# Reordering the ramp-up windows of a five-layer GRU graph pipeline, with earlier state moves through DRAM

A Trainium2 kernel in raw Bass, reviewed for correctness before it was run.

## The reference

~~~python
import numpy as np
import jax
import jax.numpy as jnp
def _softmax(x, axis=-1):
    return jax.nn.softmax(x, axis=axis)
def _gelu(x):
    return jax.nn.gelu(x, approximate=True)
def _silu(x):
    return jax.nn.silu(x)
def _sigmoid(x):
    return jax.nn.sigmoid(x)
def _layernorm(x, axis=-1, eps=1e-05):
    m = jnp.mean(x, axis=axis, keepdims=True)
    v = jnp.var(x, axis=axis, keepdims=True)
    return (x - m) / jnp.sqrt(v + eps)
def _scatter_add(tgt, idx, src, axis=0):
    return tgt.at[idx].add(src)
def _segment_sum(src, seg, n):
    return jax.ops.segment_sum(src, seg, n)
kernel_name = 'mk_adj_resnorm_d2_adj_r2_c70108'
def setup_inputs(seed: int=0):
    np.random.seed(seed)
    _w = jnp.asarray
    def _rec_inputs():
        import jax
        import jax.numpy as jnp
        _gk = jax.random.key(seed)
        x = 7.22e-05 + 1 * jax.random.normal(jax.random.fold_in(_gk, 1), (16, 512, 128), jnp.float32)
        _w = (1.0 + jnp.arange(512, dtype=jnp.float32)) ** (-0.5)
        _w = _w / _w.mean()
        _pij = jnp.clip(0.015625 * _w[:, None] * _w[None, :], 0.0, 1.0)
        _a = jax.random.uniform(jax.random.fold_in(_gk, 2), (16, 512, 512)) < _pij
        _a = jnp.logical_or(_a, jnp.swapaxes(_a, -1, -2))
        _a = jnp.logical_or(_a, jnp.eye(512, dtype=bool))
        _af = _a.astype(jnp.float32)
        _af = _af * jax.random.uniform(jax.random.fold_in(_gk, 3), (16, 512, 512), jnp.float32, 0.05, 1)
        adj = _af
        _nm = jnp.ones((16, 512), dtype=bool)
        nodemask = jnp.where(_nm, 1.0, 0.0).astype(jnp.float32)
        return (x, adj, nodemask)
    x, adj, nodemask = _rec_inputs()
    def _L0_gnn_setup():
        import jax, jax.numpy as jnp
        import numpy as np
        B, N, F_IN, F_OUT = (32, 512, 128, 128)
        EPS = 1e-08
        key = jax.random.key(seed)
        k1, k2, k3 = jax.random.split(key, 3)
        x = jax.random.normal(k1, (B, N, F_IN), dtype=jnp.float32)
        adj = jax.random.uniform(k2, (B, N, N), dtype=jnp.float32)
        fan_in, fan_out = (2 * F_IN, F_OUT)
        limit = float(np.sqrt(6.0 / (fan_in + fan_out)))
        weight = jax.random.uniform(k3, (2 * F_IN, F_OUT), minval=-limit, maxval=limit, dtype=jnp.float32)
        bias = jnp.zeros((F_OUT,), dtype=jnp.float32)
        return {'x': x, 'adj': adj, 'weight': weight, 'bias': bias}
    _L0_gnn_all = _L0_gnn_setup()
    _L0_gnn_in = {k: v for k, v in _L0_gnn_all.items() if k in ('weight', 'bias')}
    del _L0_gnn_all
    def _L1_gnn_setup():
        import jax, jax.numpy as jnp
        import numpy as np
        B, N, D, C, L = (64, 256, 128, 128, 5)
        EDGE_P = 0.02
        def _gru_cell(m, h, w_ih, w_hh, b_ih, b_hh):
            gi = m @ w_ih.T + b_ih
            gh = h @ w_hh.T + b_hh
            i_r, i_z, i_n = jnp.split(gi, 3, axis=-1)
            h_r, h_z, h_n = jnp.split(gh, 3, axis=-1)
            r = jax.nn.sigmoid(i_r + h_r)
            z = jax.nn.sigmoid(i_z + h_z)
            n = jnp.tanh(i_n + r * h_n)
            return (1.0 - z) * n + z * h
        key = jax.random.key(seed)
        ks = jax.random.split(key, 8)
        x = jax.random.normal(ks[0], (B, N, D), dtype=jnp.float32)
        adj = (jax.random.uniform(ks[1], (B, N, N)) < EDGE_P).astype(jnp.float32)
        mask = jnp.ones((B, N), dtype=jnp.float32)
        s = 1.0 / np.sqrt(C).astype(np.float32)
        weight = jax.random.uniform(ks[2], (L, C, C), minval=-s, maxval=s, dtype=jnp.float32)
        w_ih = jax.random.uniform(ks[3], (3 * C, C), minval=-s, maxval=s, dtype=jnp.float32)
        w_hh = jax.random.uniform(ks[4], (3 * C, C), minval=-s, maxval=s, dtype=jnp.float32)
        b_ih = jax.random.uniform(ks[5], (3 * C,), minval=-s, maxval=s, dtype=jnp.float32)
        b_hh = jax.random.uniform(ks[6], (3 * C,), minval=-s, maxval=s, dtype=jnp.float32)
        return dict(x=x, adj=adj, mask=mask, weight=weight, w_ih=w_ih, w_hh=w_hh, b_ih=b_ih, b_hh=b_hh)
    _L1_gnn_all = _L1_gnn_setup()
    _L1_gnn_in = {k: v for k, v in _L1_gnn_all.items() if k in ('weight', 'w_ih', 'w_hh', 'b_ih', 'b_hh')}
    del _L1_gnn_all
    return {'x': x, 'adj': adj, 'nodemask': nodemask, 'L0_gnn_weight': _L0_gnn_in['weight'], 'L0_gnn_bias': _L0_gnn_in['bias'], 'L1_gnn_weight': _L1_gnn_in['weight'], 'L1_gnn_w_ih': _L1_gnn_in['w_ih'], 'L1_gnn_w_hh': _L1_gnn_in['w_hh'], 'L1_gnn_b_ih': _L1_gnn_in['b_ih'], 'L1_gnn_b_hh': _L1_gnn_in['b_hh']}
def reference(x, adj, nodemask, L0_gnn_weight, L0_gnn_bias, L1_gnn_weight, L1_gnn_w_ih, L1_gnn_w_hh, L1_gnn_b_ih, L1_gnn_b_hh):
    import jax
    import jax.numpy as jnp
    def _L0_gnn_ref(x, adj, weight, bias):
        import jax, jax.numpy as jnp
        import numpy as np
        B, N, F_IN, F_OUT = (32, 512, 128, 128)
        EPS = 1e-08
        adj_norm = adj / (jnp.sum(adj, axis=-1, keepdims=True) + EPS)
        h_neigh = jnp.einsum('bnm,bmf->bnf', adj_norm, x)
        h_concat = jnp.concatenate([x, h_neigh], axis=-1)
        h = jnp.einsum('bnk,ko->bno', h_concat, weight) + bias
        return jax.nn.relu(h)
    def _L1_gnn_ref(x, adj, mask, weight, w_ih, w_hh, b_ih, b_hh):
        import jax, jax.numpy as jnp
        import numpy as np
        B, N, D, C, L = (64, 256, 128, 128, 5)
        EDGE_P = 0.02
        def _gru_cell(m, h, w_ih, w_hh, b_ih, b_hh):
            gi = m @ w_ih.T + b_ih
            gh = h @ w_hh.T + b_hh
            i_r, i_z, i_n = jnp.split(gi, 3, axis=-1)
            h_r, h_z, h_n = jnp.split(gh, 3, axis=-1)
            r = jax.nn.sigmoid(i_r + h_r)
            z = jax.nn.sigmoid(i_z + h_z)
            n = jnp.tanh(i_n + r * h_n)
            return (1.0 - z) * n + z * h
        A = (adj != 0).astype(x.dtype)
        h = x
        for l in range(weight.shape[0]):
            m = jnp.einsum('bnd,de->bne', h, weight[l])
            agg = jnp.einsum('bij,bid->bjd', A, m)
            h = _gru_cell(agg, h, w_ih, w_hh, b_ih, b_hh)
        return h * mask[..., None]
    x = _layernorm(x + _L0_gnn_ref(x, adj, L0_gnn_weight, L0_gnn_bias), axis=-1)
    x = _layernorm(x + _L1_gnn_ref(x, adj, nodemask, L1_gnn_weight, L1_gnn_w_ih, L1_gnn_w_hh, L1_gnn_b_ih, L1_gnn_b_hh), axis=-1)
    return x
_drawn_inputs = setup_inputs
def setup_inputs(seed=0):
    import zlib
    import numpy as np
    out = dict(_drawn_inputs(seed))
    spreads = {'L0_gnn_bias': (0.0, 0.1)}
    factors = {}
    for name, (base, spread) in spreads.items():
        noise = np.random.default_rng([zlib.crc32(name.encode()), seed]).standard_normal(out[name].shape)
        drawn = base * np.exp(spread * noise) if base else spread * noise
        out[name] = jnp.asarray(drawn.astype(out[name].dtype))
    for name, factor in factors.items():
        out[name] = (out[name] * factor).astype(out[name].dtype)
    return out
~~~

## The kernel before

This version passed the check below.

Parts that the change does not touch are left out, as marked.

~~~python
from contextlib import ExitStack
import concourse.bass as bass
from concourse import mybir
ALU = mybir.AluOpType
ACT = mybir.ActivationFunctionType
F32 = mybir.dt.float32
F32R = mybir.dt.float32r
P = 128
LAYERS = 5
LN_EPS = 1e-5
ROW_EPS = 1e-8
UNITS = ((0, 0), (3, 4), (2, 3), (1, 2), (0, 1))
SLOTS = len(UNITS)
FIRST_WINDOWS = (((0, 0), None, None, None, (0, 1)),
                 ((0, 0), (1, 2), (0, 1), None, (1, 3)),
                 ((0, 0), (1, 2), None, None, (0, 1)))
LAST_WINDOWS = (((3, 4), (1, 2), None, None, None),
                ((3, 3), (2, 3), (3, 4), None, None),
                (None, (3, 4), None, None, None))
def units_of(batches, n):
    if 0 <= n < 3:
        return FIRST_WINDOWS[n]
    if batches <= n < batches + 3:
        return LAST_WINDOWS[n - batches]
    return tuple(u if 0 <= n - u[0] < batches else None for u in UNITS)
def place(batches, batch, layer):
    for n in range(batch, batch + 4):
        if (n - batch, layer) in units_of(batches, n):
            return n, units_of(batches, n).index((n - batch, layer))
def is_moved(batches, n, slot):
    return 3 <= n < batches and slot > 0
def moved_states(batches, n, slot):
    if n < 3:
        return sum(at <= (n, slot) for at in ((2, 0), (2, 2)))
    return 2 + SLOTS * (n - 3) + slot + 1
def count(batches, n, slot, layers, turned_only=False):
    return sum(
        unit is not None and unit[1] in layers and not (turned_only and is_moved(batches, m, s))
        for m in range(0, n + 1)
        for s, unit in enumerate(units_of(batches, m))
        if m < n or s < slot
    )
class Window:
    def __init__(self, batches, first, trip=None):
        self.batches, self.first, self.trip = batches, first, trip
    def value(self, of_number):
        start = of_number(self.first)
        if self.trip is None:
            return start
        return self.trip * (of_number(self.first + 1) - start) + start
    def batch(self, back):
        return self.value(lambda n: n - back)
    def unit(self, slot):
        return units_of(self.batches, self.first)[slot]
    def unit_before(self, slot):
        if self.first == 1 and slot >= 3:
            return self.unit(2) if slot == 4 else None
        if slot == 0:
            return units_of(self.batches, self.first - 1)[SLOTS - 1]
        return self.unit(slot - 1)
    def home(self, slot):
        back, layer = self.unit(slot)
        return self.home_of(self.first - back, layer)
    def home_made(self, slot):
        back, layer = self.unit_before(slot)
        return self.home_of(self.first - (slot == 0) - back, layer + 1)
    def home_of(self, batch, layer):
        return LAYERS - 1 - layer if batch == self.batches - 1 and layer in (3, 4) else layer
    def next_turned(self, slot):
        if self.first == self.batches and slot > 0:
            return (Window(self.batches, self.first + 1), 0) if slot == 1 else None
        if self.first == self.batches + 1 and slot == 2:
            return Window(self.batches, self.first + 1), 1
        if self.first == self.batches + 2 or self.next_moved(slot):
            return None
        if self.first == 1 and slot in (2, 3):
            return (self, 4) if slot == 2 else None
        after = (self, slot + 1) if slot + 1 < SLOTS else (Window(self.batches, self.first + 1, self.trip), 0)
        unit = after[0].unit(after[1])
        return after if unit and unit[1] > 0 else None
    def next_moved(self, slot):
        return slot + 1 < SLOTS and is_moved(self.batches, self.first, slot + 1)
    def moves(self, slot):
        if self.first == 2:
            return slot in (0, 2)
        return 3 <= self.first < self.batches - 1 or self.first == self.batches - 1 and slot < 3
    def moved(self, slot):
        return self.value(lambda n: moved_states(self.batches, n, slot))
    def rows(self, each):
        return self.value(lambda n: each * (n - 2))
    def end_slot(self):
        return 2 if self.first == self.batches + 1 else 1
    def idles(self):
        return self.first == self.batches + 2
    def prepares(self):
        return -1 <= self.first < self.batches - 1
    def finishes(self):
        return 4 <= self.first < self.batches + 4
    def ends_by_rows(self):
        return self.finishes() and self.first <= self.batches
    def ramps(self):
        return self.first < 2
    def leads(self):
        return self.first < 1
    def makes_parts(self):
        return self.prepares() and self.first > 0
    def loads(self):
        return -1 <= self.first < self.batches - 2
    def units(self, slot, layers=range(LAYERS)):
        return self.value(lambda n: count(self.batches, n, slot, layers))
    def carried(self, slot):
        return self.units(slot, range(LAYERS - 1))
    def turned(self, slot):
        return self.units(slot, range(1, LAYERS))
    def turned_here(self, slot):
        return self.value(lambda n: count(self.batches, n, slot, range(1, LAYERS), True))
    def until_made(self, slot, layers=range(LAYERS)):
        def up_to(n):
            back, layer = units_of(self.batches, n)[slot]
            m, s = place(self.batches, n - back, layer - 1)
            return count(self.batches, m, s + 1, layers)
        return self.value(up_to)
    def prepared(self, each, k):
        return self.value(lambda n: each * (n + 1) + k)
    def young(self, each, k):
        return self.value(lambda n: each * n + k)
    def finished(self, each, k):
        return self.value(lambda n: each * (n - 4) + k)
    def freed(self, each=1):
        return self.value(lambda n: each * (n - 3))
    def last_layers(self):
        def up_to(n):
            m, s = place(self.batches, n - 4, LAYERS - 1)
            return count(self.batches, m, s + 1, range(LAYERS))
        return self.value(up_to)
def program(nc, x, xt, adj, adjt, mask, w0, b0, wlt, wiht, whht, gru_b, out):
    B, N, D = x.shape
    C = N // P
    G = 3
    assert D == P and N == 512 and wlt.shape[0] == LAYERS and B >= 6
    with ExitStack() as ctx:
        def sb(name, shape, dtype=F32):
            return ctx.enter_context(nc.sbuf_tensor(name, shape, dtype))
        def bank(name):
            return ctx.enter_context(nc.psum_tensor(name, [P, 512], F32))
        def sem(name):
            return ctx.enter_context(nc.semaphore(name))
# ... lines 148 to 172 left out
        RING, KEPT = 4, 5
        WARM = 11
# ... lines 175 to 212 left out
        SQ = 32
        Q = P // SQ
        KINDS = range(1, LAYERS + 1)
        blocks = sb("blocks", [P, Q, C, SQ])
        passage = {k: nc.dram_tensor(f"passage{k}", [P, N], F32, kind="Internal").ap() for k in KINDS}
        rows = {k: sb(f"rows{k}", [P, Q, C, SQ]) for k in KINDS}
        ps_tok = bank("ps_tok")
        ps_hn, ps_r, ps_z, ps_in = bank("ps_hn"), bank("ps_r"), bank("ps_z"), bank("ps_in")
# ... lines 221 to 273 left out
        s_tok_hi = sem("s_tok_hi")
        s_tok_lo = sem("s_tok_lo")
        s_agg = sem("s_agg")
        s_agg_hi = sem("s_agg_hi")
# ... lines 278 to 292 left out
        s_passed = sem("s_passed")
        s_rows = {k: sem(f"s_rows{k}") for k in KINDS}
        s_last = sem("s_last")
        s_end_read = sem("s_end_read")
# ... lines 297 to 307 left out
            with eng.Fori(0, B - 5) as trip:
                window(Window(B, 4, trip))
            for n in range(B - 1, B + 4):
                window(Window(B, n))
        def before_candidate(w, slot):
            return (w.first, slot) in ((1, 4), (2, 0))
        def tokens(tile):
            return tile[:].rearrange("p (c f j) -> p c f j", c=C, f=Q)
        def rows_by_tokens(k):
            return rows[k][:].rearrange("p f c j -> p c f j")
        def turned_bank(w):
            return ps_b[1] if w.leads() else ps_tok
        product_bank = (ps_tok, ps_hn, ps_r, ps_z, ps_in)
        block = ctx.enter_context(nc.Block())
        @block.sync
        def _(sp):
            def load_xt(b):
                sp.dma_start(xt_in[:], xt[b]).then_inc(s_xt_in, 16)
            def load_adjt(b):
                sp.dma_start(adjt_in[:], adjt[b].rearrange("(c p) m -> p c m", p=P)).then_inc(s_adjt_in, 16)
            def load_x(b):
                sp.dma_start(x_in[:], x[b].rearrange("(c p) d -> p c d", p=P)).then_inc(s_x_in, 16)
            def load_adj(b):
                sp.dma_start(adj_in[:], adj[b].rearrange("(c p) m -> p c m", p=P)).then_inc(s_adj_in, 16)
            sp.sem_inc(s_stored, 16)
            for half in range(2):
                ts = slice(half * 2 * P, (half + 1) * 2 * P)
                sp.dma_start(xt_in[:, ts], xt[0][:, ts]).then_inc(s_first_xt[half], 16)
            for j in range(C):
                sp.dma_start(adjt_in[:, j, :], adjt[0][j * P:(j + 1) * P, :]).then_inc(s_first_adjt[j], 16)
            sp.dma_start(bias0[:], b0.partition_broadcast(P)).then_inc(s_bias0, 16)
            for c in range(C):
                sp.dma_start(adj_in[:, c, :], adj[0][c * P:(c + 1) * P, :]).then_inc(s_first_adj[c], 16)
            sp.sem_inc(s_xt_in, 16)
            sp.sem_inc(s_adjt_in, 2 * 16)
            sp.sem_inc(s_adj_in, 2 * 16)
            sp.dma_start(wih_t[:], wiht).then_inc(s_weights, 16)
            sp.dma_start(wl_t[:], wlt.rearrange("l p d -> p l d")).then_inc(s_weights, 16)
            load_x(0)
            sp.dma_start(whh_t[:], whht).then_inc(s_whh_in, 16)
            sp.wait_ge(s_xt_lo, 1)
            load_xt(1)
            sp.dma_start(gru_bias[:], gru_b).then_inc(s_small, 16)
            sp.dma_start(mask_cols[:], mask).then_inc(s_small, 16)
            sp.dma_start(second_adjt[:], adjt[1].rearrange("(c p) m -> p c m", p=P)).then_inc(s_second_adjt, 16)
            sp.dma_start(second_adj[:], adj[1].rearrange("(c p) m -> p c m", p=P)).then_inc(s_second_adj, 16)
            sp.wait_ge(s_pre1, 1)
            load_x(1)
            def pass_on(w, slot):
                k = w.unit_before(slot)[1] + 1
                sp.wait_ge(s_blocks, w.moved(slot))
                sp.dma_start(passage[k][:], blocks[:].rearrange("p q c j -> p (q c j)")).then_inc(s_passed, 16)
                sp.wait_ge(s_passed, w.value(lambda n: 16 * moved_states(B, n, slot)))
                for q in range(Q):
                    sp.dma_start(rows[k][q * SQ:(q + 1) * SQ, :, :, :].rearrange("i f c j -> i f (c j)"),
                                 passage[k].rearrange("(f i) (q m) -> i f q m", f=Q, q=Q)[:, :, q, :]
                                 ).then_inc(s_rows[k], 16)
            def window(w):
                b = w.batch(-2) if w.loads() else None
                if w.moves(0):
                    pass_on(w, 0)
                if w.loads():
                    sp.wait_ge(s_xt_lo, w.prepared(1, 1))
                    load_xt(b)
                if w.moves(1):
                    pass_on(w, 1)
                if w.loads():
                    sp.wait_ge(s_adjt_lo, w.prepared(C, C) if w.first > 0 else C)
                    load_adjt(b)
                if w.moves(2):
                    pass_on(w, 2)
                if w.finishes():
                    sp.wait_ge(s_out, w.finished(1, 1))
                    y = x1 if w.first == B + 3 else y_out
                    sp.dma_start(out[w.batch(4)].rearrange("(c p) d -> p c d", p=P), y[:]).then_inc(s_stored, 16)
                if w.moves(3):
                    pass_on(w, 3)
                if w.loads():
                    sp.wait_ge(s_pre1, w.prepared(1, 1))
                    load_x(b)
                    sp.wait_ge(s_row_sum, w.prepared(C, C) if w.first > 0 else C)
                    sp.wait_ge(s_edges, w.prepared(C, C) if w.first > 0 else C)
                    load_adj(b)
                if w.moves(4):
                    pass_on(w, 4)
            for n in range(4):
                window(Window(B, n))
            with sp.Fori(0, B - 6) as trip:
                window(Window(B, 4, trip))
            for n in range(B - 2, B + 4):
                window(Window(B, n))
            sp.wait_ge(s_stored, 16 * (B + 1))
        @block.gpsimd
        def _(pool):
            pool.sem_inc(s_cent2, 1)
            nc.gpsimd.memset(zeros[:], 0.0).then_inc(s_const, 1)
            nc.gpsimd.memset(minus_half[:], -0.5).then_inc(s_const, 1)
            pool.wait_ge(s_const, 2)
            nc.gpsimd.affine_select(out=ident[:], in_=zeros[:], compare_op=ALU.not_equal, fill=1.0, base=0,
                                    pattern=[[-1, P]], channel_multiplier=1).then_inc(s_const, 1)
            def first():
                pool.wait_ge(s_whh, 1)
                nc.gpsimd.tensor_tensor(whh_lo[:], whh_t[:], raw(whh_hi[:]), ALU.subtract).then_inc(s_whh, 1)
                pool.wait_ge(s_xt_hi, 2)
                nc.gpsimd.tensor_tensor(xt_lo[:], xt_in[:], raw(xt_hi[:]), ALU.subtract).then_inc(s_xt_lo, 1)
# ... lines 413 to 419 left out
            def window(w):
# ... lines 421 to 427 left out
                def last_norm():
# ... lines 429 to 439 left out
                    nc.gpsimd.tensor_tensor(y_out[:], cent2[:],
                                            rstd2[:].rearrange("p (c o) -> p c o", o=1).to_broadcast([P, C, D]),
                                            ALU.mult).then_inc(s_out, 1)
                for slot in range(SLOTS):
                    made = w.unit_before(slot)[1] + 1 if w.unit_before(slot) else None
                    own = w.home(slot) if w.unit(slot) else None
                    new = w.home_made(slot) if made else None
                    if w.prepares():
                        if slot == 0 and w.makes_parts():
# ... lines 449 to 457 left out
                    if w.next_moved(slot):
                        pool.wait_ge(s_tok_hi, w.turned(slot + 2))
                        nc.gpsimd.tensor_tensor(tokens(tok_lo), rows_by_tokens(w.unit(slot + 1)[1]),
                                                tokens(raw(tok_hi[:])), ALU.subtract).then_inc(s_tok_lo, 1)
                    if w.prepares() and slot == 3 and not w.leads():
                        rstd1_of_batch()
                    if w.finishes() and slot == 2 and (w.prepares() or w.idles()):
                        last_norm()
                    if w.unit_before(slot) and made < LAYERS:
# ... lines 467 to 469 left out
                    if slot == 4 and w.prepares() and not w.ramps():
                        pool.wait_ge(s_h0_hi, w.prepared(1, 1))
                        nc.gpsimd.tensor_tensor(h_lo[0][:], h[0][:], raw(h_hi[0][:]),
                                                ALU.subtract).then_inc(s_h0_lo, 1)
                    if w.unit(slot):
                        pool.wait_ge(s_z, w.units(slot + 1))
                        nc.gpsimd.tensor_tensor(z_h[:], z_gate[:], h[own][:], ALU.mult).then_inc(s_zh, 1)
# ... lines 477 to 483 left out
        def _(act):
# ... lines 485 to 494 left out
            def row_sum_of(c, of, earlier):
                if earlier is not None:
                    act.wait_ge(s_row_sum, earlier)
                nc.scalar.activation(sum_of[:] if c != 1 or earlier is not None else r_gate[:], of[:, c, :], ACT.Copy,
                                     accum_out=row_sum[:, c:c + 1]).then_inc(s_row_sum, 1)
            def first():
# ... lines 501 to 511 left out
                for c in (0, 1):
                    act.wait_ge(s_first_adj[c], 16)
                    row_sum_of(c, adj_in, None)
                act.wait_ge(s_nsum, 1)
                evacuate(mean_t[:], ps_b[2][:]).then_inc(s_nsum_out, 1)
# ... lines 517 to 527 left out
                    last = evacuate(tok_hi[:, c * P:(c + 1) * P], x1[:, c, :])
                last.then_inc(s_x1_hi, 1)
                act.wait_ge(s_x1t, 1)
                evacuate(h_hi[0][:], ps_b[2][:]).then_inc(s_h0_hi, 1)
                act.wait_ge(s_second_adjt, 16)
                for j in (0, 1):
                    evacuate(adjt_hi[:, j, :], second_adjt[:, j, :]).then_inc(s_adjt_hi, 1)
                y_hi_of(0, 3)
                y_hi_of(1, 4)
            def window(w):
                def adjt_hi_of(j):
                    evacuate(adjt_hi[:, j, :], adjt_in[:, j, :]).then_inc(s_adjt_hi, 1)
                def xt_hi_of_batch():
                    act.wait_ge(s_xt_in, w.prepared(16, 16))
                    evacuate(xt_hi[:], xt_in[:]).then_inc(s_xt_hi, 1)
                def mean_t_of_batch():
                    act.wait_ge(s_nsum, w.prepared(1, 1))
                    evacuate(mean_t[:], ps_b[2][:]).then_inc(s_nsum_out, 1)
                def h0_of_batch():
                    act.wait_ge(s_x1t, w.prepared(1, 1))
                    evacuate(h[0][:], ps_b[1][:]).then_inc(s_h0, 1)
                def h0_hi_of_batch():
                    act.wait_ge(s_h0, w.prepared(1, 1))
                    evacuate(h_hi[0][:], h[0][:]).then_inc(s_h0_hi, 1)
                def agg_hi_of(slot):
                    act.wait_ge(s_agg, w.units(slot + 1))
                    evacuate(agg_hi[:], ps_tok[:]).then_inc(s_agg_hi, 1)
                def x1_hi_of_batch():
                    act.wait_ge(s_x1, w.prepared(C, C))
                    evacuate(tok_hi[:], x1[:].rearrange("p c d -> p (c d)")).then_inc(s_x1_hi, 1)
                def h0_parts_of_batch():
                    act.wait_ge(s_x1t, w.prepared(1, 1))
                    evacuate(h_hi[0][:], ps_b[1][:]).then_inc(s_h0_hi, 1)
                if w.prepares() and not w.ramps():
                    kept = act.snap(w.batch(-1) % KEPT)
                for slot in range(SLOTS):
                    made = w.unit_before(slot)[1] + 1 if w.unit_before(slot) else None
                    if w.makes_parts() and slot == 0 and w.first > 1:
                        xt_hi_of_batch()
                    if before_candidate(w, slot):
                        agg_hi_of(slot)
                    if w.unit_before(slot):
                        act.wait_ge(s_npre, w.units(slot))
                        nc.scalar.activation(ps_in[:], ps_in[:], ACT.Tanh,
                                             bias=bih_cols[:, 2:3]).then_inc(s_n, 1)
                    if slot == 0 and 1 <= w.first < 3:
                        act.wait_ge(s_h0_lo, w.young(1, 1))
                        evacuate(h[0][:], ps_b[1][:]).then_inc(s_h0, 1)
                    if w.unit(slot) and not before_candidate(w, slot):
                        agg_hi_of(slot)
                    if w.next_moved(slot):
                        k = w.unit(slot + 1)[1]
                        act.wait_ge(s_rows[k], w.rows(4 * 16))
                        evacuate(tokens(tok_hi), rows_by_tokens(k)).then_inc(s_tok_hi, 1)
                    if slot == 0 and w.first == 1:
                        xt_hi_of_batch()
                    if w.prepares():
                        if slot == 0 and w.makes_parts():
                            act.wait_ge(s_adjt_in, w.prepared(16, 16))
                            adjt_hi_of(0)
                            adjt_hi_of(1)
                        if slot == 0 and w.first == 0:
                            for j in (2, 3):
                                evacuate(adjt_hi[:, j, :], second_adjt[:, j, :]).then_inc(s_adjt_hi, 1)
                            act.wait_ge(s_h0_lo, 1)
                            evacuate(h[0][:], ps_b[2][:]).then_inc(s_h0, 1)
                            act.wait_ge(s_second_adj, 16)
                            row_sum_of(0, second_adj, C + 0)
                        if slot == 1 and w.first > 0:
                            act.wait_ge(s_adj_in, w.prepared(16, 16))
                            for c in range(C):
                                row_sum_of(c, adj_in, w.prepared(C, c))
                        if slot == 1 and w.leads():
                            row_sum_of(2, second_adj, C + 2)
                            mean_t_of_batch()
                            row_sum_of(3, second_adj, C + 3)
                        if slot == 4 and not w.ramps():
                            act.wait_ge(s_agg, w.units(slot + 1))
                            act.wait_ge(s_x1, w.prepared(C, C))
                            evacuate(tok_hi[:], x1[:].rearrange("p c d -> p (c d)")).then_inc(s_x1_hi, 1)
                            evacuate(x1_kept[:, bass.ds(kept, 1), :, :].rearrange("p o c d -> p (o c d)"),
                                     x1[:].rearrange("p c d -> p (c d)")).then_inc(s_x1_kept, 1)
                    if w.next_turned(slot):
                        v, s = w.next_turned(slot)
                        act.wait_ge(s_tok, v.turned_here(s + 1))
                        evacuate(tok_hi[:], turned_bank(w)[:]).then_inc(s_tok_hi, 1)
                    if w.unit_before(slot) and made < LAYERS and not (w.leads() or slot == 4 and w.first == 1):
                        act.wait_ge(s_h, w.units(slot))
                        new = w.home_made(slot)
                        evacuate(h_hi[new][:], h[new][:]).then_inc(s_h_hi, 1)
                    if slot == 3 and w.leads():
                        new = w.home_made(1)
                        evacuate(h_hi[new][:], h[new][:]).then_inc(s_h_hi, 1)
                        evacuate(x1_kept[:, 0, :, :].rearrange("p c d -> p (c d)"),
                                 x1[:].rearrange("p c d -> p (c d)")).then_inc(s_x1_kept, 1)
                    if w.makes_parts() and slot == 0:
                        y_hi_of(0, w.prepared(2, 1))
                        y_hi_of(1, w.prepared(2, 2))
                    if w.prepares() and slot == 4 and not w.ramps():
                        h0_of_batch()
                    if w.prepares() and slot == 1 and not w.leads():
                        mean_t_of_batch()
                    if w.unit(slot):
                        act.wait_ge(s_r_sum, w.units(slot + 1))
                        if w.first == 0 and slot == 0:
                            act.wait_ge(s_rz, 1)
                        if w.first > 0 or slot > 0:
                            act.wait_ge(s_rhn, w.units(slot))
                        nc.scalar.activation(r_gate[:], ps_r[:], ACT.Sigmoid, bias=rz_bias[:, 0:1]).then_inc(s_r, 1)
                    if slot == 4 and w.ramps():
                        x1_hi_of_batch()
                    if w.prepares() and slot == 4 and not w.ramps():
                        h0_hi_of_batch()
                    if w.unit(slot):
                        act.wait_ge(s_z_sum, w.units(slot + 1))
                        if w.first > 0 or slot > 0:
                            act.wait_ge(s_h, w.units(slot))
                        nc.scalar.activation(z_gate[:], ps_z[:], ACT.Sigmoid, bias=rz_bias[:, 1:2]).then_inc(s_z, 1)
# ... lines 646 to 663 left out
        def _(dve):
# ... lines 665 to 676 left out
            def row_inverse(made):
                dve.wait_ge(s_row_sum, C * made)
                nc.vector.tensor_scalar(row_eps[:], row_sum[:], ROW_EPS, None, ALU.add).then_inc(s_rinv, 1)
            def first_edges(cs):
                for c in cs:
                    dve.wait_ge(s_first_adj[c], 16)
                    nc.vector.tensor_scalar(edges[:, 0, c, :], adj_in[:, c, :], 0.0, None,
                                            ALU.not_equal).then_inc(s_edges, 1)
            def first():
# ... lines 686 to 744 left out
            def moments1(w):
                for c in range(C):
                    nc.vector.bn_aggr(mv1[:, c, :], stats1[:, c, :]).then_inc(s_mv1, 1)
                dve.wait_ge(s_mv1, w.prepared(C, C))
                nc.vector.tensor_scalar(var1[:], mv1[:, :, 1], LN_EPS, None, ALU.add).then_inc(s_var1, 1)
            def norm1(w):
                dve.wait_ge(s_rstd1, w.prepared(1, 1))
# ... lines 752 to 754 left out
            def window(w):
# ... lines 756 to 763 left out
                def edges_of(cs):
                    for c in cs:
                        nc.vector.tensor_scalar(edges[:, bass.ds(ring, 1), c, :].rearrange("p o m -> p (o m)"),
                                                (adj_in if w.first > 0 else second_adj)[:, c, :], 0.0, None, ALU.not_equal).then_inc(s_edges, 1)
                def h0_lo_of(made):
                    dve.wait_ge(s_h0_hi, made)
# ... lines 770 to 777 left out
                def pre2_of_batch():
                    if w.ends_by_rows():
                        dve.wait_ge(s_rows[LAYERS], w.finished(4 * 16, 4 * 16))
                    else:
                        dve.wait_ge(s_last, w.first - B)
# ... lines 783 to 786 left out
                    for c in range(C):
                        last = nc.vector.scalar_tensor_tensor(
                            out=pre[:, c, :].rearrange("p (f j) -> p f j", f=Q),
                            in0=rows[LAYERS][:, :, c, :] if w.ends_by_rows() else
                            ps_b[1][:, c * P:(c + 1) * P].rearrange("p (f j) -> p f j", f=Q),
                            scalar=mask_cols[:, bass.ds(b * C + c, 1)],
# ... lines 793 to 796 left out
                def moments2():
                    for c in range(C):
                        nc.vector.bn_aggr(mv[:, c, :], stats[:, c, :]).then_inc(s_mv2, 1)
                    dve.wait_ge(s_mv2, w.finished(C, C))
                    nc.vector.tensor_scalar(var[:], mv[:, :, 1], LN_EPS, None, ALU.add).then_inc(s_var2, 1)
                def stats2_of(cs):
                    for c in cs:
# ... lines 804 to 816 left out
                if w.finishes():
                    kept = dve.snap(w.batch(4) % KEPT)
                for slot in range(SLOTS):
                    if w.unit_before(slot):
                        dve.wait_ge(s_in_sum, w.units(slot))
# ... lines 822 to 862 left out
                    if slot in (0, 2) and w.first == 1:
                        new_state(slot)
                    if w.unit(slot) and not before_candidate(w, slot):
                        dve.wait_ge(s_agg_hi, w.units(slot + 1))
                        low_part(agg_lo[:], ps_tok[:], agg_hi[:]).then_inc(s_agg_lo, 1)
# ... lines 868 to 883 left out
                    if w.moves(slot):
                        dve.wait_ge(s_h, w.units(slot))
                        if w.first > 2 or slot > 0:
                            dve.wait_ge(s_passed, w.value(lambda n: 16 * (moved_states(B, n, slot) - 1)))
                        nc.vector.transpose(blocks[:].rearrange("p q c j -> p c q j"),
                                            h[w.home_made(slot)][:].rearrange("p (c q j) -> p c q j", c=C, q=Q)
# ... lines 890 to 922 left out
                    if w.next_turned(slot):
                        v, s = w.next_turned(slot)
                        dve.wait_ge(s_tok_hi, v.turned(s + 1))
                        low_part(tok_lo[:], turned_bank(w)[:], tok_hi[:]).then_inc(s_tok_lo, 1)
                    if w.prepares():
                        if slot == 0 and w.makes_parts():
# ... lines 929 to 938 left out
                    if slot == 1 and w.first == 1:
                        edges_of(range(C))
                    if w.unit(slot):
                        dve.wait_ge(s_r, w.units(slot + 1))
                        nc.vector.scalar_tensor_tensor(out=r_hn[:], in0=ps_hn[:], scalar=bhh_cols[:, 2:3],
# ... lines 944 to 953 left out
        def _(pe):
# ... lines 955 to 1010 left out
            def window(w):
# ... lines 1012 to 1016 left out
                def gate(dst, g, hi, lo, weights_hi, weights_lo, start, stop):
                    gs = slice(g * D, (g + 1) * D)
                    return split_product(dst[:], weights_hi[:, gs], weights_lo[:, gs], hi[:], lo[:], start, stop)
                ring = [pe.snap(w.batch(back) % RING) if w.first - back >= 0 else None for back in range(4)]
                def edges_from(c, back):
                    return edges[:, bass.ds(ring[back], 1), c, :].rearrange("p o m -> p (o m)")
                def state_products(slot):
                    layer = w.unit(slot)[1]
                    if layer == 0:
                        if w.first == 0:
# ... lines 1027 to 1031 left out
                    own = w.home(slot)
                    if w.first > 0 or slot > 0:
                        pe.wait_ge(s_rhn, w.units(slot))
                    gate(ps_hn, 2, h_hi[own], h_lo[own], whh_hi, whh_lo, True, True)
                    if w.first > 0 or slot > 0:
                        pe.wait_ge(s_z, w.units(slot))
                    else:
# ... lines 1039 to 1043 left out
                def last_state():
# ... lines 1045 to 1047 left out
                    last.then_inc(s_last, 1)
                for slot in range(SLOTS):
                    unit = w.unit(slot)
                    layer = w.unit(slot)[1] if w.unit(slot) else None
                    if unit:
                        if layer == 0:
                            if w.first == 0:
# ... lines 1055 to 1058 left out
                        else:
                            parted = w.leads() or is_moved(B, w.first, slot)
                            pe.wait_ge(s_tok_hi if parted else s_tok_lo, w.turned(slot + 1))
                        for c in range(C):
                            if w.first == 0 and slot == 0:
                                pe.wait_ge(s_edges, c + 1)
                            nc.tensor.matmul(ps_tok[:], tok_hi[:, c * P:(c + 1) * P], edges_from(c, unit[0]),
                                             start=c == 0, stop=False)
                        if layer == 0:
                            pe.wait_ge(s_x1_lo, w.young(1, 1))
                        elif parted:
                            pe.wait_ge(s_tok_lo, w.turned(slot + 1))
                        for c in range(C):
                            last = nc.tensor.matmul(ps_tok[:], tok_lo[:, c * P:(c + 1) * P],
                                                    edges_from(c, unit[0]), start=False, stop=c == C - 1)
                        last.then_inc(s_agg, 1)
                    if w.prepares():
# ... lines 1076 to 1083 left out
                    if slot == 1 and w.finishes() and not w.ends_by_rows() and not w.idles():
                        last_state()
                    if unit:
                        state_products(slot)
                    if slot == 1 and w.idles():
                        last_state()
                    if w.prepares() and slot == 4 and not w.ramps():
                        first_state()
                    if unit and w.next_turned(slot):
                        pe.wait_ge(s_agg_lo, w.units(slot + 1))
                    if w.next_turned(slot):
# ... lines 1095 to 1102 left out
                    if w.prepares():
# ... lines 1104 to 1109 left out
                        if slot == 1:
                            pe.wait_ge(s_own, w.prepared(2, 2))
                            neighbour_sums((2, 3), w.prepared(C, 0)).then_inc(s_nsum, 1)
                    if unit:
                        wi_hi, wi_lo = wc_hi[:, layer, :], wc_lo[:, layer, :]
                        pe.wait_ge(s_agg_lo, w.units(slot + 1))
                        gate(ps_r, 0, agg_hi, agg_lo, wi_hi, wi_lo, False, True).then_inc(s_r_sum, 1)
                        gate(ps_z, 1, agg_hi, agg_lo, wi_hi, wi_lo, False, True).then_inc(s_z_sum, 1)
                        if w.first > 0 or slot > 0:
                            pe.wait_ge(s_h, w.units(slot))
                        gate(ps_in, 2, agg_hi, agg_lo, wi_hi, wi_lo, True, True).then_inc(s_in_sum, 1)
# ... lines 1121 to 1126 left out
def kernel(x, adj, nodemask, L0_gnn_weight, L0_gnn_bias, L1_gnn_weight, L1_gnn_w_ih, L1_gnn_w_hh, L1_gnn_b_ih,
# ... lines 1128 to 1149 left out
    for name, a in laid_out.items():
        a = _np.ascontiguousarray(a)
        arrays[f"in_{name}_dram"] = a
        args.append(nc.dram_tensor(f"in_{name}_dram", a.shape, _mybir.dt.from_np(a.dtype), kind="ExternalInput").ap())
    args.append(nc.dram_tensor("out_dram", x.shape, _mybir.dt.float32, kind="ExternalOutput").ap())
# ... lines 1155 to 1157 left out
~~~

## The change

The start of the software pipeline is packed more tightly. Batch 1 runs its layer 3 in window 2 instead of window 3, batch 2 runs its layer 1 one slot earlier, and window 3 is left with one slot empty. The states that travel through `blocks`, `passage` and `rows` in windows 2 and 3 are listed in `FIRST_MOVED`, and the `s_rows` thresholds become dependent on the layer. An extra wait before the row loads of window 3 slot 0 keeps `rows[4]` of batch 0 until it has been read.

~~~diff
--- before.py
+++ after.py
@@ -12,14 +12,16 @@
 UNITS = ((0, 0), (3, 4), (2, 3), (1, 2), (0, 1))
 SLOTS = len(UNITS)
 FIRST_WINDOWS = (((0, 0), None, None, None, (0, 1)),
                  ((0, 0), (1, 2), (0, 1), None, (1, 3)),
-                 ((0, 0), (1, 2), None, None, (0, 1)))
+                 ((0, 0), (1, 2), None, (0, 1), (1, 3)),
+                 ((0, 0), (3, 4), None, (1, 2), (0, 1)))
 LAST_WINDOWS = (((3, 4), (1, 2), None, None, None),
                 ((3, 3), (2, 3), (3, 4), None, None),
                 (None, (3, 4), None, None, None))
+FIRST_MOVED = ((2, 0), (2, 4), (3, 0), (3, 1), (3, 2), (3, 4))
 def units_of(batches, n):
-    if 0 <= n < 3:
+    if 0 <= n < 4:
         return FIRST_WINDOWS[n]
     if batches <= n < batches + 3:
         return LAST_WINDOWS[n - batches]
     return tuple(u if 0 <= n - u[0] < batches else None for u in UNITS)
@@ -29,11 +31,11 @@
             return n, units_of(batches, n).index((n - batch, layer))
 def is_moved(batches, n, slot):
     return 3 <= n < batches and slot > 0
 def moved_states(batches, n, slot):
-    if n < 3:
-        return sum(at <= (n, slot) for at in ((2, 0), (2, 2)))
-    return 2 + SLOTS * (n - 3) + slot + 1
+    if n < 4:
+        return sum(at <= (n, slot) for at in FIRST_MOVED)
+    return len(FIRST_MOVED) + SLOTS * (n - 4) + slot + 1
 def count(batches, n, slot, layers, turned_only=False):
     return sum(
         unit is not None and unit[1] in layers and not (turned_only and is_moved(batches, m, s))
         for m in range(0, n + 1)
@@ -78,17 +80,17 @@
         after = (self, slot + 1) if slot + 1 < SLOTS else (Window(self.batches, self.first + 1, self.trip), 0)
         unit = after[0].unit(after[1])
         return after if unit and unit[1] > 0 else None
     def next_moved(self, slot):
-        return slot + 1 < SLOTS and is_moved(self.batches, self.first, slot + 1)
+        return slot + 1 < SLOTS and is_moved(self.batches, self.first, slot + 1) and bool(self.unit(slot + 1))
     def moves(self, slot):
-        if self.first == 2:
-            return slot in (0, 2)
-        return 3 <= self.first < self.batches - 1 or self.first == self.batches - 1 and slot < 3
+        if self.first < 4:
+            return (self.first, slot) in FIRST_MOVED
+        return self.first < self.batches - 1 or self.first == self.batches - 1 and slot < 3
     def moved(self, slot):
         return self.value(lambda n: moved_states(self.batches, n, slot))
-    def rows(self, each):
-        return self.value(lambda n: each * (n - 2))
+    def rows(self, each, k):
+        return self.value(lambda n: each * (n - 3 if k == 3 else n - 2))
     def end_slot(self):
         return 2 if self.first == self.batches + 1 else 1
     def idles(self):
         return self.first == self.batches + 2
@@ -356,8 +358,10 @@
             def pass_on(w, slot):
                 k = w.unit_before(slot)[1] + 1
                 sp.wait_ge(s_blocks, w.moved(slot))
                 sp.dma_start(passage[k][:], blocks[:].rearrange("p q c j -> p (q c j)")).then_inc(s_passed, 16)
+                if (w.first, slot) == (3, 0):
+                    sp.wait_ge(s_tok_lo, w.turned(2))
                 sp.wait_ge(s_passed, w.value(lambda n: 16 * moved_states(B, n, slot)))
                 for q in range(Q):
                     sp.dma_start(rows[k][q * SQ:(q + 1) * SQ, :, :, :].rearrange("i f c j -> i f (c j)"),
                                  passage[k].rearrange("(f i) (q m) -> i f q m", f=Q, q=Q)[:, :, q, :]
@@ -576,9 +580,9 @@
                     if w.unit(slot) and not before_candidate(w, slot):
                         agg_hi_of(slot)
                     if w.next_moved(slot):
                         k = w.unit(slot + 1)[1]
-                        act.wait_ge(s_rows[k], w.rows(4 * 16))
+                        act.wait_ge(s_rows[k], w.rows(4 * 16, k))
                         evacuate(tokens(tok_hi), rows_by_tokens(k)).then_inc(s_tok_hi, 1)
                     if slot == 0 and w.first == 1:
                         xt_hi_of_batch()
                     if w.prepares():
~~~

## The check

The check is the build for the chip, then a run in the instruction-level simulator with its race detector on. The run must end, and the outputs must be finite and agree with the reference within bounds. The ways it can end:

A. it passes
B. a data race: two accesses to the same memory (SBUF, PSUM or DRAM) that nothing orders, a PSUM bank conflict among them
C. a semaphore race: a wait that different increments can meet, or an increment or clear that is not ordered with a wait and can change what the wait sees
D. deadlock or hang: instructions wait on each other for ever, whether the build finds the cycle, the simulator stops, or the run times out
E. NaN or inf turns up in an output or on the way
F. wrong values: finite, but they differ from the reference by more than the check allows
G. a read of memory that was never written or still holds another tile's data, or an access out of bounds
H. the build refuses the kernel: no space, an operand or instruction that the hardware rules do not allow, or a check of the builder such as low-precision accumulation
I. the chip stops the program with an error

## The review, before the run

**Schedule.** Every layer of batches 0 to 2 still runs once and in order. Batch 1 is w1s0, w1s2, w2s1, w2s4, w4s1. Batch 2 is w2s0, w2s3, w3s3, w4s2, w5s1. The gap at w3s2 is handled: `next_moved(1)` is now false, `next_turned(1)` finds no unit, and `unit_before(3)` is None.

**Move counts.** The six entries of `FIRST_MOVED` carry k = 4, 2, 4, 1, 5, 3. From window 4 on, `moved_states` is 6+5(n-4)+slot+1, which is linear. For `s_rows`, k=4 has 1 set at window 3 and 2 at window 4, k=3 has 1 at window 4, and k=2 and k=1 have 1 at window 3. All match `rows(each, k)`.

**`rows[4]`.** The (3,0) reload waits for `s_tok_lo` at `w.turned(2)`. That count is reached by Pool's read of batch 0's rows, which itself follows ACT's read. This is safe, does not deadlock, and keeps the new `s_rows[4]` increments behind ACT's wait.

**`passage[4]`.** The new wait stands after `sp.dma_start(passage[k][:], ...)`. The four row DMAs of (2,0) read `passage[4]`, and only ACT waits for their `s_rows[4]`, in window 3 slot 0 after `agg_hi_of(0)`. The (3,0) write of `passage[4]` is gated by `s_blocks` alone. DVE's transpose there follows `s_h`, `s_agg_hi` and `s_passed` >= 32, and no visible one of these follows ACT's row wait. Both DMAs come from SP, but the Trainium skill's page "DMA: Bandwidth & Descriptors" says a shared queue does not order two DMAs and a completion wait is needed. This is likely a write after read in DRAM that nothing orders. Formerly the next `passage[4]` write came at (3,3), well after the wait.

**`h[4]`, `h_hi[4]`, `h_lo[4]`.** `home_of` gives 4 for layer 4 of every batch but the last.
- Batch 0's state 4 is made in w2s0 and used by unit (3,4) in w3s1.
- Batch 1's state 4 is now made in w3s0, with `home_made(0)` = 4. It overwrites batch 0's state first. `home_of` already avoids this same collision for the last batch.
- `z_h` in w3s1 reads `h[4]` after `s_z`, which follows `s_h`, so it reads batch 1's state. That would give wrong values for batch 0.
- `h_hi[4]` is rewritten by ACT before its slot 0 sigmoid, so PE's `s_rhn` wait orders it.
- `h_lo[4]` is rewritten by Pool after its slot 0 `tok_lo` step. PE's `gate(ps_hn, 2, h_hi[own], h_lo[own], ...)` in w3s1 follows `s_tok_lo` and `s_rhn`, neither of which covers that write. If the hidden wait uses `until_made`, it asks only for the count up to (1,4), which is 6. Pool's write and PE's read are then unordered.

**Loop arithmetic.** `Window(B, 4, trip)` interpolates between n=4 and n=5. For slot 1, `until_made` over `range(LAYERS-1)` gives count(2,5)=10 and then count(4,3)=15, so 10+5t. The true need from t=1 is 11+4t. States available before PE's slot 1 number at most 14+4t, so a wait on this value hangs from t=5, and B=16 gives t up to 10. `last_layers` also becomes nonlinear (12, 16, then 21), which matters only if it is used inside the loop.

**Other places.** The `ps_tok` and `tok_hi` hand-offs around the empty slots are closed by the earlier `s_agg` and `s_agg_lo` waits. The SP loads for window 3 are issued before the new wait.

**Order of failure.** The unordered accesses occur in window 3, before any loop hang and before outputs are compared. The least trusted place is state 4 of batches 0 and 1 in window 3 slots 0 and 1, in `passage[4]` and in `h_lo[4]`.

A 2%, B 64%, C 3%, D 16%, E 1%, F 12%, G 1%, H 1%, I 0%.

Forecast: B

## The result

The version failed with a data race.

~~~text
RaceCondition: Single-core race (core 0)
READ(h_lo4) without proper synchronization with prior op WRITE(h_lo4) which is Pool instruction #51, but this READ is only synchronized with Pool instructions through #50.
Prior Instruction I-419 :  PL TensorTensor wait:S[s_h_hi]>=10 out=[dt.float32r@h_lo4_set:[[512, 128], [1, 512]]] in=[dt.float32@h4_set:[[512, 128], [1, 512]], dt.float32@h_hi4_set:[[512, 128], [1, 512]]] op=AluOpType.subtract  update:S[s_h_lo]++1
Current Instruction I-2907 :  PE Matmult out=[dt.float32@ps_hn_set:[[512, 128], [1, 512]]] in=[dt.float32r@h_lo4_set:[[512, 128], [1, 512]], dt.float32r@whh_hi_set+256:[[384, 128], [1, 128]]] start_tensor_calc=False stop_tensor_calc=False tile_size=(128, 128) tile_position=(0, 0) 
~~~

## The repair

A later version passed the same check. Against the failing version:

~~~diff
--- before.py
+++ after.py
@@ -7,24 +7,24 @@
 F32R = mybir.dt.float32r
 P = 128
 LAYERS = 5
 LN_EPS = 1e-5
 ROW_EPS = 1e-8
 UNITS = ((0, 0), (3, 4), (2, 3), (1, 2), (0, 1))
 SLOTS = len(UNITS)
 FIRST_WINDOWS = (((0, 0), None, None, None, (0, 1)),
                  ((0, 0), (1, 2), (0, 1), None, (1, 3)),
-                 ((0, 0), (1, 2), None, (0, 1), (1, 3)),
-                 ((0, 0), (3, 4), None, (1, 2), (0, 1)))
+                 ((0, 0), (1, 2), (2, 4), (0, 1), None),
+                 ((0, 0), None, (2, 3), (1, 2), (0, 1)))
 LAST_WINDOWS = (((3, 4), (1, 2), None, None, None),
                 ((3, 3), (2, 3), (3, 4), None, None),
                 (None, (3, 4), None, None, None))
-FIRST_MOVED = ((2, 0), (2, 4), (3, 0), (3, 1), (3, 2), (3, 4))
+FIRST_MOVED = ((2, 2), (2, 3), (2, 4), (3, 1), (3, 3), (3, 4))
 def units_of(batches, n):
     if 0 <= n < 4:
         return FIRST_WINDOWS[n]
     if batches <= n < batches + 3:
         return LAST_WINDOWS[n - batches]
     return tuple(u if 0 <= n - u[0] < batches else None for u in UNITS)
 def place(batches, batch, layer):
     for n in range(batch, batch + 4):
         if (n - batch, layer) in units_of(batches, n):
@@ -83,19 +83,19 @@
     def next_moved(self, slot):
         return slot + 1 < SLOTS and is_moved(self.batches, self.first, slot + 1) and bool(self.unit(slot + 1))
     def moves(self, slot):
         if self.first < 4:
             return (self.first, slot) in FIRST_MOVED
         return self.first < self.batches - 1 or self.first == self.batches - 1 and slot < 3
     def moved(self, slot):
         return self.value(lambda n: moved_states(self.batches, n, slot))
     def rows(self, each, k):
-        return self.value(lambda n: each * (n - 3 if k == 3 else n - 2))
+        return self.value(lambda n: each * (n - 3 if k == 4 else n - 2))
     def end_slot(self):
         return 2 if self.first == self.batches + 1 else 1
     def idles(self):
         return self.first == self.batches + 2
     def prepares(self):
         return -1 <= self.first < self.batches - 1
     def finishes(self):
         return 4 <= self.first < self.batches + 4
     def ends_by_rows(self):
@@ -353,20 +353,18 @@
             sp.dma_start(mask_cols[:], mask).then_inc(s_small, 16)
             sp.dma_start(second_adjt[:], adjt[1].rearrange("(c p) m -> p c m", p=P)).then_inc(s_second_adjt, 16)
             sp.dma_start(second_adj[:], adj[1].rearrange("(c p) m -> p c m", p=P)).then_inc(s_second_adj, 16)
             sp.wait_ge(s_pre1, 1)
             load_x(1)
             def pass_on(w, slot):
                 k = w.unit_before(slot)[1] + 1
                 sp.wait_ge(s_blocks, w.moved(slot))
                 sp.dma_start(passage[k][:], blocks[:].rearrange("p q c j -> p (q c j)")).then_inc(s_passed, 16)
-                if (w.first, slot) == (3, 0):
-                    sp.wait_ge(s_tok_lo, w.turned(2))
                 sp.wait_ge(s_passed, w.value(lambda n: 16 * moved_states(B, n, slot)))
                 for q in range(Q):
                     sp.dma_start(rows[k][q * SQ:(q + 1) * SQ, :, :, :].rearrange("i f c j -> i f (c j)"),
                                  passage[k].rearrange("(f i) (q m) -> i f q m", f=Q, q=Q)[:, :, q, :]
                                  ).then_inc(s_rows[k], 16)
             def window(w):
                 b = w.batch(-2) if w.loads() else None
                 if w.moves(0):
                     pass_on(w, 0)
~~~

## Which parts matter

Each of these was run through the same check:

- only the part of the repair at lines 92 to 92 (from `return self.value(lambda n: each * (n - 3 if k == 3 else n - 2))`) of the failing version: failed with a data race, as before
- only the part of the repair at lines 362 to 363 (from `if (w.first, slot) == (3, 0):`) of the failing version: failed with a data race ("RaceCondition: Single-core race (core 0) / WRITE(rows4) without proper synchronization with prior op READ(rows4) which is Pool instruction #50, but this WRITE is only synchronized with Pool instructions through #47. The current op is SDMA packets on HWDGE queue of SP (qSPDynamicHW) engines 0,1,2,3,4,5,6,7,8,9,10,11,12,13,14,15 (#44 on engine 0). / Prior Instruction I-416 :  PL TensorTensor wait:S[s_tok_hi]>=8 out=[dt.float32r@tok_lo_set:[[512, 128], [1, 512]]] in=[dt.float32@rows4_set:[[512, 128], [32, 4], [128, 4], [1, 32]], dt.float32@tok_hi_set:[[512,")
- the repair without its part at lines 92 to 92 (from `return self.value(lambda n: each * (n - 3 if k == 3 else n - 2))`) of the failing version: deadlocked ("DeadlockException: Deadlock detected! / simulate(): machine quiescent with 13 timeline(s) still parked — deadlock: /   core 0 I-1820: parked on SemWait { wait: SyncWait { sync_type: semaphore, id: 138, ant_name: Some("s_y_hi"), wait_mode: sem_ge_reg, wait_value: None, wait_reg: Some("DVE_tmp_1817") }, receive_overhead_ns: 7 }")
- the repair without its part at lines 362 to 363 (from `if (w.first, slot) == (3, 0):`) of the failing version: passed the check

## Why

**What the change did.** `home_of` gives state 4 of every batch but the last the same buffers: `h[4]`, `h_hi[4]` and `h_lo[4]`. The new `FIRST_WINDOWS` lets two batches need them at once.

- Batch 0's state 4 comes from `(1, 3)` in window 1 slot 4 and is made in window 2 slot 0. It is read by unit `(3, 4)` in window 3 slot 1.
- Batch 1's `(1, 3)` now stands in window 2 slot 4. Its state 4 is therefore made in window 3 slot 0, one slot before that read.

**How the message arises.** Units of layers 0 to 3 number 2, 4 and 4 in windows 0 to 2. The Pool instruction with `wait:S[s_h_hi]>=10` is therefore the `h_lo[4]` write of window 3 slot 0, for batch 1.

The `rows4` message of another run names Pool #50. It is the `tok_lo` step with `wait:S[s_tok_hi]>=8`, and `w.turned(2)` in window 3 is 1+3+3+1 = 8. In Pool's code that step stands just before the `h_lo` write, which is #51.

In window 3 slot 1, PE waits `s_tok_lo` for that same 8, which orders it after #50. It then runs `gate(ps_hn, 2, h_hi[own], h_lo[own], ...)` with `own` = 4. No printed wait reaches #51, and the tool says the same. Any wait of PE on `s_h_lo` lies in lines left out. A count for batch 0's own state would be 6, which fits.

**More than a missing wait.** The read is meant to get batch 0's state. A wait for #51 would order this pair and deliver batch 1's. `z_h` has the same trouble: its `s_z` follows `s_h` for a count that includes batch 1's state 4, so it reads the overwritten `h[4]`.

**What the repair does.** The new windows put batch 0's layer 4 at window 2 slot 2 and batch 1's layer 3 at window 3 slot 2. Batch 1's state 4 is then made in window 3 slot 3, after batch 0's last use. The lifetimes no longer overlap, so this is a cure. `FIRST_MOVED` restates the moves; their kinds become 3, 5, 2, 1, 4, 3.

- **The `rows` line** cannot cure alone: by itself it still raced. It must accompany the new schedule, for without it the repair deadlocked. In window 4 slot 0, ACT would wait `s_rows[4]` >= 128. Only the move at (3, 3) has come before, giving 64. The next move of kind 4 is at (4, 3), later in code order and dependent on units after ACT's wait.
- **The added `s_tok_lo` wait** is neither fault nor cure. Removing it alone exposed a race on `rows4`, so it did guard that buffer. In the repaired schedule (3, 0) moves nothing, so the lines are dead; the repair passed with them still present.

**Not settled.** The new windows and `FIRST_MOVED` were not run apart. Whether the failing version would also have hung in its loop, or raced on `passage[4]`, is not shown. In the `rows4` run the tool did not report `passage[4]`, which SP writes earlier, and named `rows4`. That does not show that a chip orders the two DMAs on `passage[4]`.

## On a chip

Yes, by the code: batch 1's state 4 replaces batch 0's in `h[4]` before batch 0's layer 4 reads it, so batch 0's output would be wrong. The low part would depend on timing, because the Trainium skill's architecture page says engines run in parallel and synchronize only through semaphores. No chip run is shown.

## The review in hindsight

The forecast was right, and the review named the access that failed. The deciding step was to follow `home_of` for layer 4 and place the making of batch 1's state (w3s0) before batch 0's use (w3s1). It then saw that PE's printed waits, `s_tok_lo` and `s_rhn`, do not cover Pool's later `h_lo[4]` write. The tool's "through #50" is that same `s_tok_lo` count. The review also saw that `z_h` would read batch 1's state and give wrong values for batch 0.

One step claimed more than the printed code shows. It called `passage[4]` "a write after read in DRAM that nothing orders", although SP itself waits `s_passed` >= 32 in (2,4), for a DMA that it issued after those row DMAs, before it reaches (3,0). No run reported that race. The run without the `s_tok_lo` wait named `rows4` instead, which SP writes after `passage[4]`.

The hang it worked out, 10+5t against a need of 11+4t, rested on a hidden use of `until_made` and was not run. In the repaired schedule the same sum gives 11 and then 15, which is 4 per trip.

## What to carry to other kernels

When a pipeline schedule is repacked, list for every buffer indexed by layer the slot where each batch's value is made and the slot of its last read, and look for two batches alive at once. Do this for every copy of the value: here the added wait protected `rows[4]`, while `h_lo[4]` had the same overlap and no guard. A wait that orders the pair does not help if the new value lands before the old one is read. Wait thresholds derived from the schedule must move with it: keeping the old `rows` rule with the new windows deadlocked.
